# A change to a kernel

A Trainium2 kernel in raw Bass. Each change is traced through the code before it is run; then its result is given, and at the end why.

## The inputs

From the reference program:

~~~python
kernel_name = 'mk_vit_tower_d1_tok_img256_r4_82aa3e'
~~~

The reference program's inputs, by name, type and shape:

~~~text
x: float32 [2, 64, 64, 64]
L0_tok_conv1_w: float32 [16, 64]
L0_tok_conv1_b: float32 [16]
L0_tok_bn_gamma: float32 [16]
L0_tok_bn_beta: float32 [16]
L0_tok_bn_mean: float32 [16]
L0_tok_bn_var: float32 [16]
L0_tok_conv2_w: float32 [9, 16]
L0_tok_conv2_b: float32 [9]
L0_attn_edge_index: int32 [2, 16384]
L0_attn_Wq: float32 [64, 64]
L0_attn_bq: float32 [64]
L0_attn_Wk: float32 [64, 64]
L0_attn_bk: float32 [64]
L0_attn_Wv: float32 [64, 64]
L0_attn_bv: float32 [64]
L0_attn_Wo: float32 [64, 64]
L0_attn_bo: float32 [64]
L0_attn_gamma: float32 [64]
L0_attn_beta: float32 [64]
L0_ffn_Wr: float32 [64, 8]
L0_ffn_br: float32 [8]
L0_ffn_W1: float32 [8, 64, 128]
L0_ffn_b1: float32 [8, 128]
L0_ffn_W2: float32 [8, 128, 64]
L0_ffn_b2: float32 [8, 64]
L0_ffn_gamma: float32 [64]
L0_ffn_beta: float32 [64]
~~~

## The kernel

This version passes the check below. Parts that the changes do not touch are left out, as marked.

~~~python
from contextlib import ExitStack
import concourse.bass as bass
from concourse import mybir
ALU = mybir.AluOpType
ACT = mybir.ActivationFunctionType
AX = mybir.AxisListType.X
F32 = mybir.dt.float32
BF16 = mybir.dt.bfloat16
FP16 = mybir.dt.float16
I32 = mybir.dt.int32
U32 = mybir.dt.uint32
P = 128
# ... lines 13 to 18 left out
):
    B, C, IH, IW = x.shape
    CR = conv1_w.shape[0]
    KK = conv2_w.shape[0]
    D = IW
    N = C * IH
    EDGES = edge_index.shape[1]
    NODES = 512
    H = 8
    DH = D // H
    HEADS = B * H
    NE, _, HID = W1.shape
    TOPK = 2
    CAPACITY = float(-(-B * N * 5 // (4 * NE)))
    TILE = 512
    TILES = N // TILE
# ... lines 35 to 37 left out
    CHUNKS = EDGES // P
    GROUP = 16
# ... lines 40 to 42 left out
    Q_PART = [0, 0, 1, 1, 0, 2, 1, 2]
    K_PART = [0, 1, 0, 1, 2, 0, 2, 1]
    MAXROW = DH * len(Q_PART)
    KROWS = MAXROW + 3
    HPR = HEADS // 2
    MB = NODES // P
    with ExitStack() as ctx:
        def sb(name, shape, dt=F32):
            return ctx.enter_context(nc.sbuf_tensor(name, shape, dt))
        def sem(name):
            return ctx.enter_context(nc.semaphore(name))
# ... lines 54 to 57 left out
        q_stack = region_a[:, :].bitcast(BF16).rearrange("p (h n) -> p h n", h=HEADS)
        k_stack = region_b[:, :].bitcast(BF16).rearrange("p (h n) -> p h n", h=HEADS)
# ... lines 60 to 71 left out
        probs = region_c[:, 0:3 * 8 * TILE].rearrange("p (r g m n) -> p r g m n", r=3, g=4, m=2)
        pv_sb = region_c[:, QK0:QK0 + 2 * TILE].rearrange("p (q n) -> p q n", q=2)
# ... lines 74 to 94 left out
        mask_t = sb("mask_t", [P, MB, NODES], BF16)
        mask_n = sb("mask_n", [P, MB, NODES], BF16)
# ... lines 97 to 103 left out
        id_f = sb("id_f", [P, P])
        id_b = sb("id_b", [P, P], BF16)
# ... lines 106 to 108 left out
        sel_v = sb("sel_v", [P, D])
        sel_d = sb("sel_d", [P, D])
# ... lines 111 to 113 left out
        bn_col = sb("bn_col", [B * CR, 5])
        bn_tmp = sb("bn_tmp", [B * CR, 4])
# ... lines 116 to 127 left out
        ones_b = sb("ones_b", [HEADS * MB, 2, P], BF16)
        edge_ncol = sb("edge_ncol", [P, CHUNKS])
        edge_nval = sb("edge_nval", [P, CHUNKS])
        zb = sb("zb", [P, 4])
        sq = sb("sq", [P, 2, TILE])
# ... lines 133 to 141 stand in the diff
        rt = sb("rt", [B, 96])
        rt_idx = sb("rt_idx", [B, 8], U32)
        eye2 = sb("eye2", [B, B])
        ones2 = sb("ones2", [B, P])
# ... lines 146 to 149 left out
        w2_sel = sb("w2_sel", [P, B * TOPK, D])
        w2_mean = sb("w2_mean", [P, B * TOPK])
        w2_c = sb("w2_c", [P, B * TOPK, D])
        b1_sel = sb("b1_sel", [P, B * TOPK])
        b2_sel = sb("b2_sel", [P, TOPK])
        b2_mix = sb("b2_mix", [P, 1])
        c3b = sb("c3b", [P, 1])
# ... lines 157 to 211 stand in the diff
        def scalar_chunks(c):
            return sum(by_scalar(k) for k in range(c + 1))
        def head_of(u, hp, g):
            return 8 * u + 2 * g + hp
        BATCHES = [range(0, 4), range(4, TILES)]
# ... lines 217 to 225 left out
        def _(sp):
            sp.dma_start(edges[:, :, :], edge_index.rearrange("r (p c) -> p r c", p=P)).then_inc(S["edges_in"], 16)
            sp.wait_ge(S["zeroed"], 1)
            for b in range(B):
                sp.dma_start(w1_bd[C * b:C * b + C, CR * b:CR * b + CR],
# ... lines 231 to 238 stand in the diff
                             x[b].rearrange("c h w -> (c h) w").rearrange("(t p) w -> p t w", p=P))\
                    .then_inc(S["xtok_in"], 16)
            for n, w in enumerate((Wq, Wk, Wv, Wo)):
                for b in range(B):
                    sp.dma_start(qkvo[D * b:D * b + D, n, D * b:D * b + D], w).then_inc(S["weights_in"], 16)
            for n, v in enumerate((bq, bk, bv, bo, attn_gamma, attn_beta, ffn_gamma, ffn_beta)):
                sp.dma_start(cols[:, n:n + 1], cols_of(v, [[0, B], [1, D], [1, 1]])).then_inc(S["weights_in"], 16)
            sp.dma_start(bv_bc[:, :], cols_of(bv, [[0, P], [0, B], [1, D]])).then_inc(S["weights_in"], 16)
            sp.dma_start(wr_st[:, :], cols_of(Wr, [[0, B], [NE, D], [1, NE]])).then_inc(S["weights_in"], 16)
            sp.dma_start(br_bc[:, :], cols_of(br, [[0, B], [1, NE]])).then_inc(S["weights_in"], 16)
            sp.wait_ge(S["late_consts"], 1)
            sp.wait_ge(S["conv1_done"], TILES)
            for n in range(MAXROW, KROWS):
                sp.dma_start(q_stack[n:n + 1, :, :], ones_b[:, 0, :]).then_inc(S["stacks_in"], 16)
            sp.wait_ge(S["turned"], TILES)
            for n in range(MAXROW, KROWS):
                sp.dma_start(k_stack[n:n + 1, :, :], ones_b[:, 1, :]).then_inc(S["stacks_in"], 16)
            sp.wait_ge(S["qk_split"], 1)
            for n in range(3):
                sp.dma_start(part_dram[n].rearrange("q p n -> p q n"), qk_part[:, n, :, :]).then_inc(S["parts_out"], 16)
            sp.wait_ge(S["parts_out"], 48)
            for u in range(len(Q_PART)):
# ... lines 261 to 269 stand in the diff
                e = expert_of(sp, n)
                sp.dma_start(w1_sel[o, n, :], W1[bass.ds(e, 1), :, :].rearrange("e d f -> (e d) f"))\
                    .then_inc(w1_in[n], 16)
            for t in range(TILES):
                if t in BATCHES[-1]:
                    sp.wait_ge(S["o_copied_late"], t - BATCHES[-1][0] + 1)
                else:
                    sp.wait_ge(S["o_copied"], t + 1)
                for b in range(B):
                    sp.dma_start(out[b].rearrange("(t p) d -> p t d", p=P)[:, 4 * t:4 * t + 4, :],
                                 o_tok[:, 4 * t:4 * t + 4, D * b:D * b + D]).then_inc(S["stored"], 16)
            sp.wait_ge(S["stored"], 16 * B * TILES)
        @block.gpsimd
        def _(pool):
            steps = [0]
            def then(ins):
                steps[0] += 1
                ins.then_inc(S["chain_g"], 1)
                pool.wait_ge(S["chain_g"], steps[0])
            def diagonal(view, base, pattern):
                then(pool.affine_select(out=view, in_=view, compare_op=ALU.not_equal, fill=1.0, base=base,
                                        pattern=pattern, channel_multiplier=1))
# ... lines 292 to 310 left out
            pool.tensor_tensor(cent_m[:, :], id_f[:, :], mean_m[:, :], ALU.subtract).then_inc(S["consts_ready"], 1)
            then(pool.memset(ones_b[:, 0, :], 0.0))
            pool.memset(ones_b[:, 1, :], 1.0).then_inc(S["late_consts"], 1)
            vp = v_pad[:, :, :].rearrange("p m (g h o d) -> p m g h o d", h=2, o=4, d=DH)
            then(pool.memset(v_pad[:, :, :], 0.0))
            for m in range(MB):
                then(pool.memset(vp[:, m, :, 0, 1, :], 1.0))
                then(pool.memset(vp[:, m, :, 1, 3, :], 1.0))
            for m in (sel_v, sel_d, id_b, eye2, selb):
                then(pool.memset(m[:], 0.0))
            then(pool.memset(ones2[:, :], 1.0))
            diagonal(id_b[:, :], 0, [[-1, P]])
            diagonal(eye2[:, :], 0, [[-1, B]])
            for b in range(B):
                diagonal(selb[:, D * b:D * b + D], -b, [[0, D]])
            for m, off in ((sel_v, 0), (sel_d, DH)):
                diagonal(m[:, :].rearrange("p (g d) -> p g d", d=DH), -off, [[-2 * DH, D // DH], [-1, DH]])
            then(pool.memset(w1_sel[:, :, :], 0.0))
            pool.memset(msum[:, :], 0.0).then_inc(S["late_consts"], 1)
            for n in range(3 * TILES):
                pool.wait_ge(S["products"], n + 1)
                pool.tensor_tensor(prod[:, n % 4, 0, :], prod[:, n % 4, 0, :], prod[:, n % 4, 1, :], ALU.add)\
                    .then_inc(S["prod_half"], 1)
# ... lines 334 to 348 stand in the diff
                    .then_inc(S["b2_in"], 16)
            for t in range(TILES):
                pool.wait_ge(S["z3_ready"], t + 1)
                if t >= 4:
                    pool.wait_ge(S["var3_done"], t - 3)
                pool.tensor_tensor(sq3[:, t % 4, :], z3[:, tile_of(t)], z3[:, tile_of(t)], ALU.mult)\
                    .then_inc(S["sq3_ready"], 1)
        @block.vector
        def _(dve):
            steps = [0]
            def link(ins):
                steps[0] += 1
                ins.then_inc(S["chain_v"], 1)
                dve.wait_ge(S["chain_v"], steps[0])
# ... lines 363 to 365 left out
            for m in (id_f, mean_m, shift_m):
# ... lines 367 to 370 left out
            dve.wait_ge(S["edges_in"], 16)
# ... lines 372 to 374 left out
            nc.vector.tensor_scalar(edge_val[:, :], edge_hi[:, :], float(FIELD - 1), 1.0, ALU.mult, ALU.add)
            link(nc.vector.scalar_tensor_tensor(edge_col[:, :], edge_hi[:, :], -float(NODES // 2), edge_col[:, :],
                                                ALU.mult, ALU.add))
            nc.vector.tensor_scalar(edge_nval[:, :], edge_hi[:, :], -float(FIELD - 1), -1.0, ALU.mult, ALU.add)
            nc.vector.tensor_scalar(edge_ncol[:, :], edge_col[:, :], -1.0, None, ALU.mult).then_inc(S["edges_ready"], 1)
# ... lines 380 to 385 left out
            def onehots(chunks):
                for c in chunks:
                    k = c % GROUP
                    if c >= GROUP:
                        dve.wait_ge(S["chunk_counted"], c - GROUP + 1)
                    if not by_scalar(c):
                        nc.vector.tensor_scalar(col_hot[:, k, :], iota[:, 0:NODES // 2], edge_col[:, c:c + 1],
                                                edge_val[:, c:c + 1], ALU.is_equal, ALU.mult)
                    nc.vector.tensor_scalar(row_hot[:, k, :], iota[:, :], edge_row[:, c:c + 1], None, ALU.is_equal)\
# ... lines 395 to 408 stand in the diff
                nc.vector.tensor_tensor(
                    wd_t[:, w * n:w * n + w, :, :].rearrange("p t b k -> p t (b k)"),
                    ps[:, 4 + n, 0:w * B * KK].rearrange("p (t m) -> p t m", m=B * KK),
                    bass.AP(c2b_bc, 0, [[B * KK, P], [0, w], [1, B * KK]]), ALU.add).then_inc(S["wd_ready"], 1)
            dve.wait_ge(S["weights_in"], 16 * WEIGHT_DMAS)
            link(nc.vector.tensor_reduce(wo_mean[:, :], qkvo[:, 3, :], AX, ALU.add))
            nc.vector.tensor_copy(ccols[:, 0:1], cols[:, 3:4])
            nc.vector.tensor_copy(ccols[:, 2:3], cols[:, 7:8])
            link(nc.vector.tensor_scalar(wo_mean[:, :], wo_mean[:, :], 1.0 / D, None, ALU.mult))
            for b in range(B):
                o = slice(D * b, D * b + D)
                nc.vector.tensor_scalar(wo_c[o, o], qkvo[o, 3, o], wo_mean[o, 0:1], None, ALU.subtract)
            nc.vector.tensor_tensor(ccols[:, 1:2], cols[:, 5:6], cols[:, 7:8], ALU.add).then_inc(S["woc_ready"], 1)
            def weights(part):
# ... lines 423 to 432 left out
            def product(n):
# ... lines 434 to 436 left out
                nc.vector.tensor_tensor(
# ... lines 438 to 440 left out
                    ALU.mult).then_inc(S["products"], 1)
            def norm1(t):
                dve.wait_ge(S["rstd_ready"], t + 1)
                nc.vector.scalar_tensor_tensor(a1[:, tile_of(t)], ps[:, 2, :], zb[:, 2:3],
                                               rstd[:, t % 2, :], ALU.add, ALU.mult).then_inc(S["a1_ready"], 1)
            def split_qk(part):
# ... lines 447 to 458 left out
                elif part == 3:
# ... lines 460 to 464 left out
                    for hp in range(2):
                        nc.vector.tensor_tensor(vp[:, :, :, hp, 2 * hp, :], vs[:, :, :, hp, :],
                                                bass.AP(bv_bc, hp * DH, [[P, P], [0, MB], [2 * DH, HPR], [1, DH]]),
                                                ALU.add).then_inc(S["vpad_ready"], 1)
            def decode_mask():
                merge(GROUPS - 1)
                dve.wait_ge(S["counts_merged"], GROUPS)
                link(nc.vector.tensor_scalar(cnt, cnt_acc, FIELD - 1, None, ALU.bitwise_and))
                nc.vector.tensor_scalar(mask_t[:, 0:2, :], cnt.rearrange("p (a n) -> p a n", a=2),
                                        0.0, MASKED, ALU.is_equal, ALU.mult).then_inc(S["mask_ready"], 1)
                nc.vector.tensor_scalar(mask_t[:, 2:4, :], cnt_acc.rearrange("p (a n) -> p a n", a=2),
                                        float(FIELD), MASKED, ALU.is_lt, ALU.mult).then_inc(S["mask_ready"], 1)
            dve.wait_ge(S["wds_ready"], 6)
            dve.wait_ge(S["x_ready"], TILES)
            for s in range(TILES + 1):
                for j in range(3):
                    n = 3 * s + j
                    if s < TILES:
                        product(n)
                    if j == 0 and s >= 2:
                        norm1(s - 2)
                    if s < TILES:
                        onehots(beside_product(n))
# ... lines 488 to 494 stand in the diff
                dve.wait_ge(S["zr_ready"], k + 1)
                link(nc.vector.scalar_tensor_tensor(tnorm[:, 0, :], ps[:, norm_bank(k), :], zb[:, 1:2] if t == 0 else zb[:, 0:1],
                                                    rstd[:, 0, :], ALU.add, ALU.mult))
                nc.vector.scalar_tensor_tensor(h1[:, tile_of(t)], tnorm[:, 0, :], cols[:, 4:5], hb[:, tile_of(t)],
                                               ALU.mult, ALU.add).then_inc(S["h1_ready"], 1)
            def norm2(k):
                t = (k + 1) % TILES
                dve.wait_ge(S["r2_ready"], k + 1)
                link(nc.vector.scalar_tensor_tensor(a2[:, tile_of(t)], ps[:, norm_bank(k), :], zb[:, 3:4], rstd[:, 1, :],
                                                    ALU.add, ALU.mult))
                nc.vector.tensor_reduce(a2_sum[:, t:t + 1], a2[:, tile_of(t)], AX, ALU.add).then_inc(S["a2_ready"], 1)
            def norms(kind, k):
                if kind == "v":
# ... lines 508 to 529 stand in the diff
                link(nc.vector.reciprocal(att[o, :], ps[d, 6 + u, :]))
                nc.vector.tensor_tensor(att[o, :], ps[o, 6 + u, :], att[o, :], ALU.mult).then_inc(S["att_ready"], 1)
# ... lines 532 to 540 stand in the diff
                    attended(0)
            norm_z(LAST - 2)
            take_pv(1)
            attended(1)
            for kind, k in BEHIND:
                norms(kind, k)
            dve.wait_ge(S["a2_ready"], TILES)
            link(nc.vector.tensor_reduce(mcol[:, :], a2_sum[:, :], AX, ALU.add))
            nc.vector.tensor_copy(msum[0:D, 0:1], mcol[0:D, :])
            nc.vector.tensor_copy(msum[D:P, 1:2], mcol[D:P, :]).then_inc(S["ms_ready"], 1)
            lg, e1, rw, ld, v8 = (rt[:, 8 * k:8 * k + 8] for k in range(5))
            sc = [rt[:, 48 + k:49 + k] for k in range(8)]
            def softmax(src, tmp, dst, s_max, s_sum, turn):
                link(nc.vector.tensor_reduce(s_max, src, AX, ALU.max))
                nc.vector.tensor_scalar(s_max, s_max, -1.0, None, ALU.mult).then_inc(S["rt_step"], 1)
                dve.wait_ge(S["rt_exp"], turn)
                link(nc.vector.tensor_reduce(s_sum, tmp, AX, ALU.add))
                link(nc.vector.reciprocal(s_sum, s_sum))
                return nc.vector.tensor_scalar(dst, tmp, s_sum, None, ALU.mult)
# ... lines 560 to 571 left out
            nc.vector.tensor_scalar(sc[4], v8[:, 0:1], -1.0, None, ALU.mult).then_inc(S["rt_step"], 1)
# ... lines 573 to 582 left out
            dve.wait_ge(S["w2_in"], 16 * B * TOPK)
            link(nc.vector.tensor_reduce(w2_mean[:, :], w2_sel[:, :, :], AX, ALU.add))
            link(nc.vector.tensor_scalar(w2_mean[:, :], w2_mean[:, :], 1.0 / D, None, ALU.mult))
            for n in range(B * TOPK):
                last = nc.vector.tensor_scalar(w2_c[:, n, :], w2_sel[:, n, :], w2_mean[:, n:n + 1], wb4[:, n:n + 1],
                                               ALU.subtract, ALU.mult)
            last.then_inc(S["w2c_ready"], 1)
            dve.wait_ge(S["b2_in"], 16 * B * TOPK)
            link(nc.vector.tensor_tensor(b2_sel[:, :], b2_sel[:, :], wcol[:, :], ALU.mult))
            nc.vector.tensor_reduce(b2_mix[:, :], b2_sel[:, :], AX, ALU.add).then_inc(S["b2m_ready"], 1)
# ... lines 593 to 599 left out
            def finish(t):
                dve.wait_ge(S["r3_ready"], t + 1)
                link(nc.vector.tensor_tensor(tnorm[:, t % 2, :], z3[:, tile_of(t)], rstd3[:, t % 4, :], ALU.mult))
                nc.vector.scalar_tensor_tensor(h1[:, tile_of(t)], tnorm[:, t % 2, :], cols[:, 6:7], h1[:, tile_of(t)],
                                               ALU.mult, ALU.add).then_inc(S["o_ready"], 1)
# ... lines 605 to 613 left out
            for n, t in enumerate(late):
                mix(t)
                if n < len(early):
                    give(early[n])
            for t in late:
                finish(t)
# ... lines 620 to 625 stand in the diff
                ins.then_inc(S["chain_a"], 1)
                act.wait_ge(S["chain_a"], steps[0])
            def hot_columns(chunks):
                for c in chunks:
                    if by_scalar(c):
                        k, n = c % GROUP, scalar_chunks(c)
                        act.wait_ge(S["chunk_counted"], c - GROUP + 1)
                        if n > 2:
                            act.wait_ge(S["cols_hot"], n - 2)
                        nc.scalar.activation(hot_tmp[:, n % 2, :], iota[:, 0:NODES // 2], ACT.Square,
                                             bias=edge_ncol[:, c:c + 1]).then_inc(S["hot_squared"], 1)
                        act.wait_ge(S["hot_squared"], n)
# ... lines 638 to 644 stand in the diff
                act.wait_ge(S["chunk_counted"], GROUP * (g + 1))
                if g >= 1:
                    act.wait_ge(S["counts_merged"], g)
# ... lines 648 to 650 left out
            for t in range(TILES):
                act.wait_ge(S["conv1_done"], t + 1)
                nc.scalar.activation(y_relu[:, tile_of(t)], ps[0:B * CR, 4 + t % 2, :], ACT.Relu,
                                     bias=bn_tmp[:, 3:4], scale=bn_tmp[:, 2:3]).then_inc(S["relu_done"], 1)
            copy_counts(0)
            xp = x_pad.rearrange("p (c h) -> p c h", h=PAD)
            for t in range(TILES):
# ... lines 658 to 668 left out
            def rsqrt(src, ln, dst, var_sem, n, out_sem):
                act.wait_ge(S[var_sem], n)
                link(nc.scalar.activation(ln, src, ACT.Ln, bias=EPS))
                nc.scalar.activation(dst, ln, ACT.Exp, scale=-0.5).then_inc(S[out_sem], 1)
            act.wait_ge(S["woc_ready"], 1)
            act.wait_ge(S["edges_ready"], 1)
            act.wait_ge(S["iota_ready"], 1)
            hot_columns(beside_product(0))
            for s in range(TILES + 1):
                for j in range(3):
# ... lines 679 to 694 left out
                    if s >= 1 and j == 2:
                        t = s - 1
                        if t >= 2:
                            act.wait_ge(S["a1_ready"], t - 1)
# ... lines 699 to 704 left out
                if s == TILES:
                    for n in range(MB):
                        act.wait_ge(S["mask_turned"], n + 1)
                        nc.scalar.activation(mask_n[:, n, :], ps[:, 6 + n % 2, 0:256].bitcast(BF16), ACT.Copy)\
                            .then_inc(S["mask_n_ready"], 1)
            def z_square(k):
# ... lines 711 to 713 left out
                nc.scalar.activation(sq[:, 0, :], ps[:, norm_bank(k), :], ACT.Square, bias=zb[:, 1:2] if k == LAST else zb[:, 0:1])\
# ... lines 715 to 725 left out
            def c_rsqrt(k):
                if k >= 1:
                    act.wait_ge(S["a2_ready"], k)
                    act.wait_ge(S["r2_ready"], k)
# ... lines 730 to 750 stand in the diff
                act.wait_ge(S["rt_step"], turn + 1)
                nc.scalar.activation(rt[:, 8:16], rt[:, 0:8], ACT.Exp, bias=rt[:, 48 + 2 * turn:49 + 2 * turn])\
                    .then_inc(S["rt_exp"], 1)
            act.wait_ge(S["rt_step"], 3)
            nc.scalar.activation(rt[:, 56:58], rt[:, 32:34], ACT.Exp, bias=rt[:, 52:53]).then_inc(S["rt_exp"], 1)
# ... lines 756 to 763 stand in the diff
                for n in range(B * TOPK):
                    act.wait_ge(S["up_done"], B * TOPK * t + n + 1)
                    if t >= 2:
                        act.wait_ge(S["down_done"], t - 1)
                    nc.scalar.activation(hid[:, t % 2, n, :], ps[:, n, :], ACT.Gelu, bias=b1_sel[:, n:n + 1])\
# ... lines 769 to 785 left out
        def _(pe):
            def count(chunks):
                for c in chunks:
                    g, k = c // GROUP, c % GROUP
                    if k == 0 and g >= 2:
                        pe.wait_ge(S["counts_copied"], g - 1)
                    pe.wait_ge(S["onehot"], c + 1)
                    if by_scalar(c):
                        pe.wait_ge(S["cols_hot"], scalar_chunks(c))
                    for j in range(2):
# ... lines 796 to 802 stand in the diff
                if t >= 2:
# ... lines 804 to 810 stand in the diff
                last = pe.matmul(ps[:, 4 + n, B * KK * k:B * KK * k + B * KK], y_relu[:, P * t:P * t + P], c2_bd[:, :],
                                 start=True, stop=True)
                if k == 15:
                    last.then_inc(S["conv2_done"], 1)
            pe.wait_ge(S["xtok_in"], 32)
            pe.wait_ge(S["ident_ready"], 1)
            for t in range(4 * TILES):
                if t % 4 == 0 and t >= 16:
                    pe.wait_ge(S["x_ready"], t // 4 - 3)
                last = pe.transpose(ps[:, (t // 4) % 4, P * (t % 4):P * (t % 4) + P], x_tok[:, t, :], id_f[:, :])
                if t % 4 == 3:
                    last.then_inc(S["turned"], 1)
            pe.wait_ge(S["wd_ready"], 2)
            pe.wait_ge(S["consts_ready"], 1)
            pe.wait_ge(S["x_ready"], TILES)
            for j in range(3):
                for h2 in range(2):
                    n = 2 * j + h2
                    for b in range(B):
                        last = pe.matmul(
# ... lines 831 to 834 left out
                    last.then_inc(S["regrouped"], 1)
            pe.wait_ge(S["woc_ready"], 1)
            pe.transpose(ps[:, 3, 0:P], qkvo[:, 2, :], id_f[:, :]).then_inc(S["wvt_done"], 1)
# ... lines 838 to 846 left out
            for s in range(TILES + 1):
                if 2 <= s < TILES:
                    if s == QKV_STEP + 1:
                        pe.wait_ge(S["qk_ready"], 2)
                    elif s == QKV_STEP + 2:
                        pe.wait_ge(S["vpad_ready"], 2)
                    else:
                        pe.wait_ge(S["hb_ready"], s - 1)
                for j in range(3):
# ... lines 856 to 863 left out
                    if s >= 1 and j == 0:
# ... lines 865 to 867 left out
                        else:
                            pe.wait_ge(S["a1_ready"], t)
# ... lines 870 to 879 left out
                    if s == QKV_STEP and j == 2:
                        pe.wait_ge(S["a1_ready"], 1)
# ... lines 882 to 885 left out
                    if s == QKV_STEP + 1 and j == 0:
                        for m in range(MB):
                            last = pe.matmul(ps[:, 0, P * m:P * m + P], a1[:, P * m:P * m + P], qkvo[:, 2, :],
                                             start=True, stop=True)
                        last.then_inc(S["qkv_done"], 1)
                if s == TILES:
                    pe.wait_ge(S["mask_diag"], MB)
                    pe.wait_ge(S["late_consts"], 2)
                    for n in range(MB):
                        if n >= 2:
                            pe.wait_ge(S["mask_n_ready"], n - 1)
                        for m in range(MB):
                            last = pe.transpose(ps[:, 6 + n % 2, 64 * m:64 * m + 64].bitcast(BF16),
                                                mask_t[:, m, P * n:P * n + P], id_b[:, :])
                        last.then_inc(S["mask_turned"], 1)
            def z_project(k):
                t, bank = (k + 1) % TILES, norm_bank(k)
                if 1 <= k < LAST - 1:
                    pe.wait_ge(S["a2_ready"], k)
                if t == 0:
                    pe.matmul(ps[:, bank, :], cent_m[:, :], a1[:, tile_of(t)], start=True, stop=False)
                    pe.wait_ge(S["att_ready"], B)
                    pe.matmul(ps[:, bank, :], wo_c[:, :], att, start=False, stop=True).then_inc(S["z_done"], 1)
                else:
                    pe.matmul(ps[:, bank, :], m3[:, :], a1[:, tile_of(t)], start=True, stop=True)\
                        .then_inc(S["z_done"], 1)
            def z_var(k):
                pe.wait_ge(S["zsq_ready"], k + 1)
                if 1 <= k < LAST - 1:
# ... lines 915 to 917 left out
            def c_project(k):
                pe.wait_ge(S["h1_ready"], k + 1)
                pe.matmul(ps[:, norm_bank(k), :], cent_m[:, :], h1[:, tile_of((k + 1) % TILES)], start=True, stop=True)\
                    .then_inc(S["c1_done"], 1)
            def c_var(k):
                pe.wait_ge(S["c1sq_ready"], k + 1)
                pe.wait_ge(S["zr_ready"], k + 1)
                pe.matmul(ps[:, norm_bank(k) + 1, :], mean_m[:, :], sq[:, 1, :], start=True, stop=True)\
# ... lines 926 to 954 stand in the diff
                        last = pe.matmul(ps[32 * g:32 * g + 32, 6 + u, :],
                                         v_pad[:, 2 * half + m, 32 * head:32 * head + 32], probs[:, r % 3, g, m, :],
# ... lines 957 to 991 stand in the diff
            for kind, k in BEFORE_GATHER:
                norms(kind, k)
            gather(1)
            for kind, k in BEHIND:
                norms(kind, k)
# ... lines 997 to 1011 left out
            def down(t):
# ... lines 1013 to 1015 left out
                for s in range(TOPK):
                    for b in range(B):
                        last = pe.matmul(ps[D * b:D * b + D, 4 + t % 2, :], w2_c[:, b * TOPK + s, :],
                                         hid[:, t % 2, b * TOPK + s, :], start=(s == 0), stop=(s == TOPK - 1),
                                         skip_group_check=True)
                last.then_inc(S["down_done"], 1)
            def var3(t):
# ... lines 1023 to 1025 left out
                if t in BATCHES[-1]:
                    pe.wait_ge(S["gelu_done"], B * TOPK * TILES)
                pe.matmul(ps[:, var3_bank(t), :], mean_m[:, :], sq3[:, t % 4, :], start=True, stop=True)\
                    .then_inc(S["var3_done"], 1)
            def turn_back(t):
# ... lines 1031 to 1037 left out
                for k in range(4):
                    last = pe.transpose(ps[:, 6 + t % 2, P * k:P * k + P], h1[:, TILE * t + P * k:TILE * t + P * k + P],
                                        id_f[:, :])
                last.then_inc(S["o_turned"], 1)
# ... lines 1042 to 1067 left out
def kernel(**inputs):
# ... lines 1069 to 1074 left out
    for name in _INS:
        a = _np.ascontiguousarray(inputs[name])
        arrays[f"in_{name}_dram"] = a
        args.append(nc.dram_tensor(f"in_{name}_dram", a.shape, _mybir.dt.from_np(a.dtype), kind="ExternalInput").ap())
    for i, (shape, dtype) in enumerate(_OUTS):
        dt = _mybir.dt.from_np(_np.dtype(dtype))
        args.append(nc.dram_tensor(f"out_{i}_dram", shape, dt, kind="ExternalOutput").ap())
# ... lines 1082 to 1086 left out
~~~

## The check

Each version is built for the chip and then run in the instruction-level simulator with its race detector on. The run must end, and the outputs must be finite and agree with the reference within bounds. A version can fail by a data race, a semaphore race, a deadlock, NaN or inf, wrong values, a read of memory that it has not written, or a refusal by the build. The simulator fills memory that was never written with NaN and refuses most reads of bytes that still belong to an earlier tile.

## Change 1, to the kernel above

~~~diff
--- before.py
+++ after.py
@@ -133,9 +133,9 @@
         lnv = sb("lnv", [P, 2, TILE])
         rstd = sb("rstd", [P, 2, TILE])
         nmax = sb("nmax", [P, HEADS, MB])
-        nm = sb("nm", [HEADS * MB, P])
-        nm_res = sb("nm_res", [HEADS * MB, P])
-        nm_part = sb("nm_part", [HEADS * MB, 3, P], BF16)
+        nm = sb("nm", [H * MB, P])
+        nm_res = sb("nm_res", [H * MB, P])
+        nm_part = sb("nm_part", [H * MB, 3, P], BF16)
         a2_sum = sb("a2_sum", [P, TILES])
         msum = sb("msum", [P, 2])
         mcol = sb("mcol", [P, 1])
@@ -157,55 +157,63 @@
         ps = ctx.enter_context(nc.psum_tensor("ps", [P, 8, TILE], F32))
         part_dram = nc.dram_tensor("part_dram", (3, 2, P, TILE), BF16, kind="Internal").ap()
         names = """zeroed chain_v chain_a chain_g iota_ready ident_ready consts_ready late_consts
-            edges_in edges_ready xchan_in xtok_in conv_in weights_in
+            edges_in edges_ready xchan_in xtok_in conv_in bn_in weights_in
             onehot hot_squared cols_hot chunk_counted counts_copied counts_merged mask_ready mask_diag mask_turned mask_n_ready
             bn_exp bn_ready conv1_done relu_done conv2_done wd_ready regrouped wds_ready turned x_ready
             woc_ready wvt_done wvt_ready m3_done m3_ready
             products prod_half prod_added prod_used hb_ready cent_done sq_ready var_done rstd_ready a1_ready
             qkv_done qk_ready qk_split parts_out stacks_in vpad_ready
-            s_done s_maxed nmax_turned nm_split nm_in
+            s_done s_maxed nmax_turned nm_split
             st_done exp_done pv_used pv_copied normed_sums gathered att_ready
             z_done zsq_ready zvar_done zr_ready h1_ready c1_done c1sq_ready var2_done r2_ready a2_ready
             ms_ready lg_done rt_step rt_exp rt_pe w_bc_done topw idx_ready b1_in b2_in w2_in w2c_ready b2m_ready c3_done c3_ready
             up_done gelu_done down_done z3_ready sq3_ready var3_done r3_ready o_ready o_turned o_copied o_copied_late stored""".split()
         S = {n: sem(n) for n in names}
+        nm_in = [sem(f"nm_in_{u}") for u in range(B)]
         w1_in = [sem(f"w1_in_{n}") for n in range(B * TOPK)]
         def cols_of(dram, pattern):
             return bass.AP(dram.tensor, dram.offset, pattern)
         def tile_of(t):
             return slice(TILE * t, TILE * t + TILE)
-        CONV_DMAS = 2 * B + 6
+        CONV_DMAS = 2 * B + 1
         WEIGHT_DMAS = 4 * B + 8 + 3
         STACK_DMAS = 2 * (len(Q_PART) + KROWS - MAXROW)
         SLOTS = [(kind, k) for k in range(TILES) for kind in "zvcw"]
         ROUNDS = [(u, hp, half) for u in range(2) for hp in range(2) for half in range(2)]
-        def beside(steps, slots, every, lag=0):
+        def beside(steps, slots, lag=0):
             plan = []
-            for n in range(steps):
-                k = n - lag - every // 2
-                if k >= 0 and k % every == 0 and k // every < len(slots):
-                    plan.append(("norm", slots[k // every]))
-                plan.append(("step", n))
+            for n, step in enumerate(steps):
+                plan.append(step)
+                plan += [("norm", slot) for k, slot in enumerate(slots)
+                         if n == 2 + k * (len(steps) - 4) // len(slots) + lag]
             return plan
-        S_SLOTS, S_EVERY = 8, 7
-        MIDDLE = [("z", S_SLOTS // 4), ("v", S_SLOTS // 4)]
-        T_SLOTS, T_EVERY = 10, 6
-        PLAN_S = (HEADS * MB, SLOTS[0:S_SLOTS], S_EVERY)
-        PLAN_T = (HEADS * MB, SLOTS[S_SLOTS + 2:S_SLOTS + 2 + T_SLOTS], T_EVERY)
-        assert S_SLOTS + 2 + T_SLOTS == 4 * (TILES - 3)
-        S_BANKS = 4
+        PAIRS = HEADS * MB // 2
+        WIDE = PAIRS // 2 + 4
+        NARROW_T = 2 * (PAIRS - WIDE)
+        STEPS = [("maxima", p) for p in range(PAIRS // 2 + 1)] + [("turn", 0)]
+        STEPS += [("maxima", p) for p in range(PAIRS // 2 + 1, WIDE)]
+        for p in range(WIDE, PAIRS):
+            STEPS += [("maxima", p)] + [("weights", 2 * (p - WIDE) + k) for k in range(2)]
+        STEPS += [("turn", 1)] + [("weights", n) for n in range(NARROW_T, 2 * PAIRS)]
+        PLAN = (STEPS, SLOTS[0:4 * (TILES - 3)])
+        def maxima_bank(p):
+            return 2 + (2 * (p % 2) if p < WIDE else 0)
+        def weights_bank(n):
+            return 4 + n % 2 if n < NARROW_T else 2 + n % 4
         PV_STEP, GATHER_STEP = HEADS * MB // 2 + 6, HEADS * MB // 2 + 12
         LAST = TILES - 1
         BEFORE_PV = [("z", LAST - 2), ("v", LAST - 2)]
         BEFORE_GATHER = [("c", LAST - 2)]
-        BEHIND = [("z", LAST - 1), ("w", LAST - 2), ("v", LAST - 1), ("z", LAST), ("c", LAST - 1), ("v", LAST),
-                  ("w", LAST - 1), ("c", LAST), ("w", LAST)]
+        BEHIND = [("z", LAST - 1), ("w", LAST - 2), ("v", LAST - 1), ("z", LAST), ("v", LAST), ("c", LAST - 1),
+                  ("c", LAST), ("w", LAST), ("w", LAST - 1)]
         def norm_bank(k):
             return {LAST - 1: 2, LAST: 4}.get(k, 0)
-        EARLY = 24
+        FIRST, EARLY = 4, 24
+        COUNT_STEPS = 3 * TILES - 4
+        MASK_STEP = COUNT_STEPS + 1
         def beside_product(n):
             def bound(m):
-                return min(CHUNKS, EARLY + (CHUNKS - EARLY) * m // (3 * TILES - 1))
+                return min(CHUNKS, EARLY + (CHUNKS - EARLY) * m // COUNT_STEPS)
             return range(bound(n), bound(n + 1))
         def by_scalar(c):
             return c >= EARLY and c % 2 == 1
@@ -231,8 +239,6 @@
                              conv1_w.rearrange("o c -> c o")).then_inc(S["conv_in"], 16)
                 sp.dma_start(c2_bd[CR * b:CR * b + CR, KK * b:KK * b + KK],
                              conv2_w.rearrange("k o -> o k")).then_inc(S["conv_in"], 16)
-            for n, v in enumerate((conv1_b, bn_gamma, bn_beta, bn_mean, bn_var)):
-                sp.dma_start(bn_col[:, n:n + 1], cols_of(v, [[0, B], [1, CR], [1, 1]])).then_inc(S["conv_in"], 16)
             sp.dma_start(c2b_bc[:, :], cols_of(conv2_b, [[0, P], [0, B], [1, KK]])).then_inc(S["conv_in"], 16)
             for b in range(B):
                 sp.dma_start(x_tok.rearrange("p t (b d) -> p t b d", b=B)[:, :, b, :],
@@ -261,9 +267,11 @@
                 for which, stack, part in ((0, q_stack, Q_PART[u]), (1, k_stack, K_PART[u])):
                     sp.dma_start(stack[DH * u:DH * u + DH, :, :],
                                  part_dram[part, which].rearrange("(h d) n -> d h n", d=DH)).then_inc(S["stacks_in"], 16)
-            sp.wait_ge(S["nm_split"], 1)
-            for n in range(3):
-                sp.dma_start(q_stack[MAXROW + n:MAXROW + n + 1, :, :], nm_part[:, n, :]).then_inc(S["nm_in"], 16)
+            for u in range(B):
+                sp.wait_ge(S["nm_split"], u + 1)
+                for n in range(3):
+                    sp.dma_start(q_stack[MAXROW + n:MAXROW + n + 1, H * u:H * u + H, :], nm_part[:, n, :])\
+                        .then_inc(nm_in[u], 16)
             sp.wait_ge(S["idx_ready"], 1)
             for n in range(B * TOPK):
                 o = slice(D * (n // TOPK), D * (n // TOPK) + D)
@@ -334,15 +342,17 @@
                 pool.wait_ge(S["prod_half"], n + 1)
                 pool.tensor_tensor(prod[:, n % 4, 0, :], prod[:, n % 4, 0, :], prod[:, n % 4, 2, :], ALU.add)\
                     .then_inc(S["prod_added"], 1)
-            pool.wait_ge(S["mask_ready"], 2)
-            for m in range(MB):
-                pool.affine_select(out=mask_t[:, m, :], in_=mask_t[:, m, :], compare_op=ALU.not_equal, fill=0.0,
-                                   base=P * m, pattern=[[-1, NODES]], channel_multiplier=1)\
-                    .then_inc(S["mask_diag"], 1)
+                if n == MASK_STEP + 1:
+                    pool.wait_ge(S["mask_ready"], 2)
+                    for m in range(MB):
+                        pool.affine_select(out=mask_t[:, m, :], in_=mask_t[:, m, :], compare_op=ALU.not_equal, fill=0.0,
+                                           base=P * m, pattern=[[-1, NODES]], channel_multiplier=1)\
+                            .then_inc(S["mask_diag"], 1)
             pool.wait_ge(S["idx_ready"], 1)
             experts = [expert_of(pool, n) for n in range(B * TOPK)]
             for n, e in enumerate(experts):
-                pool.dma_start(b1_sel[:, n:n + 1], b1[bass.ds(e, 1), :].rearrange("e f -> f e")).then_inc(S["b1_in"], 16)
+                pool.dma_start(w2_sel[:, n, :], W2[bass.ds(e, 1), :, :].rearrange("e f d -> (e f) d"))\
+                    .then_inc(S["w2_in"], 16)
             for n, e in enumerate(experts):
                 o = slice(D * (n // TOPK), D * (n // TOPK) + D)
                 pool.dma_start(b2_sel[o, n % TOPK:n % TOPK + 1], b2[bass.ds(e, 1), :].rearrange("e d -> d e"))\
@@ -395,14 +405,15 @@
                         .then_inc(S["onehot"], 1)
                     if k == GROUP // 2 and c >= GROUP:
                         merge(c // GROUP - 1)
-            onehots(range(0, EARLY // 3))
-            dve.wait_ge(S["conv_in"], 16 * CONV_DMAS)
+            onehots(range(0, FIRST))
+            dve.wait_ge(S["bn_in"], 16 * 5)
             dve.wait_ge(S["bn_exp"], 1)
             link(nc.vector.tensor_tensor(bn_tmp[:, 2:3], bn_col[:, 1:2], bn_tmp[:, 1:2], ALU.mult))
             link(nc.vector.tensor_tensor(bn_tmp[:, 0:1], bn_col[:, 0:1], bn_col[:, 3:4], ALU.subtract))
             nc.vector.scalar_tensor_tensor(bn_tmp[:, 3:4], bn_tmp[:, 0:1], bn_tmp[:, 2:3], bn_col[:, 2:3],
                                            ALU.mult, ALU.add).then_inc(S["bn_ready"], 1)
-            onehots(range(EARLY // 3, EARLY))
+            onehots(range(FIRST, EARLY))
+            dve.wait_ge(S["conv_in"], 16 * CONV_DMAS)
             for n in range(2):
                 dve.wait_ge(S["conv2_done"], n + 1)
                 w = IH // 4
@@ -488,7 +499,8 @@
                     if s == 0 and j < 2:
                         weights(j)
                     split_qk(n - 3 * (QKV_STEP + 1))
-            decode_mask()
+                    if n == MASK_STEP:
+                        decode_mask()
             norm1(TILES - 1)
             def norm_z(k):
                 t = (k + 1) % TILES
@@ -508,22 +520,16 @@
                     norm_z(k)
                 if kind == "w":
                     norm2(k)
-            for what, n in beside(*PLAN_S, lag=3):
-                if what == "norm":
-                    norms(*n)
-                    continue
-                dve.wait_ge(S["s_done"], n + 1)
-                nc.vector.tensor_reduce(nmax[:, n // MB, n % MB:n % MB + 1], ps[:, 2 + n % S_BANKS, :], AX, ALU.max)\
-                    .then_inc(S["s_maxed"], 1)
-            dve.wait_ge(S["nmax_turned"], 1)
-            link(nc.vector.tensor_scalar(nm[:, :], ps[0:HEADS * MB, 6, 0:P], -1.0, None, ALU.mult))
-            link(nc.vector.tensor_copy(nm_part[:, 0, :], nm[:, :]))
-            link(nc.vector.tensor_tensor(nm_res[:, :], nm[:, :], nm_part[:, 0, :], ALU.subtract))
-            link(nc.vector.tensor_copy(nm_part[:, 1, :], nm_res[:, :]))
-            link(nc.vector.tensor_tensor(nm[:, :], nm_res[:, :], nm_part[:, 1, :], ALU.subtract))
-            nc.vector.tensor_copy(nm_part[:, 2, :], nm[:, :]).then_inc(S["nm_split"], 1)
-            for kind, k in MIDDLE:
-                norms(kind, k)
+            def split_maxima(u):
+                dve.wait_ge(S["nmax_turned"], u + 1)
+                if u >= 1:
+                    dve.wait_ge(nm_in[u - 1], 48)
+                link(nc.vector.tensor_scalar(nm[:, :], ps[0:H * MB, 7, 0:P], -1.0, None, ALU.mult))
+                link(nc.vector.tensor_copy(nm_part[:, 0, :], nm[:, :]))
+                link(nc.vector.tensor_tensor(nm_res[:, :], nm[:, :], nm_part[:, 0, :], ALU.subtract))
+                link(nc.vector.tensor_copy(nm_part[:, 1, :], nm_res[:, :]))
+                link(nc.vector.tensor_tensor(nm[:, :], nm_res[:, :], nm_part[:, 1, :], ALU.subtract))
+                nc.vector.tensor_copy(nm_part[:, 2, :], nm[:, :]).then_inc(S["nm_split"], 1)
             def attended(u):
                 o, d = slice(D * u, D * u + D), slice(D * (1 - u), D * (1 - u) + D)
                 dve.wait_ge(S["gathered"], u + 1)
@@ -532,9 +538,16 @@
             def take_pv(u):
                 dve.wait_ge(S["pv_used"], len(ROUNDS) // B * (u + 1))
                 nc.vector.tensor_copy(pv_sb[:, u, :], ps[:, 6 + u, :]).then_inc(S["pv_copied"], 1)
-            for what, n in beside(*PLAN_T):
+            for what, n in beside(*PLAN, lag=2):
                 if what == "norm":
                     norms(*n)
+                elif what == "turn":
+                    split_maxima(n)
+                elif what == "maxima":
+                    h, nb = 2 * n // MB, 2 * n % MB
+                    dve.wait_ge(S["s_done"], n + 1)
+                    nc.vector.tensor_reduce(nmax[:, h, nb:nb + 2], ps[:, maxima_bank(n):maxima_bank(n) + 2, :], AX,
+                                            ALU.max).then_inc(S["s_maxed"], 1)
                 elif n == PV_STEP:
                     take_pv(0)
                 elif n == GATHER_STEP:
@@ -620,6 +633,8 @@
         @block.scalar
         def _(act):
             act.dma_start(x_chan, x.rearrange("b c h w -> (b c) (h w)")).then_inc(S["xchan_in"], 16)
+            for n, v in enumerate((conv1_b, bn_gamma, bn_beta, bn_mean, bn_var)):
+                act.dma_start(bn_col[:, n:n + 1], cols_of(v, [[0, B], [1, CR], [1, 1]])).then_inc(S["bn_in"], 16)
             steps = [0]
             def link(ins):
                 steps[0] += 1
@@ -638,7 +653,7 @@
                         nc.scalar.activation(col_hot[:, k, :], hot_tmp[:, n % 2, :], ACT.Relu, bias=edge_val[:, c:c + 1],
                                              scale=edge_nval[:, c:c + 1]).then_inc(S["cols_hot"], 1)
             nc.scalar.preload_act_table_set(NORM_SET)
-            act.wait_ge(S["conv_in"], 16 * CONV_DMAS)
+            act.wait_ge(S["bn_in"], 16 * 5)
             link(nc.scalar.activation(bn_tmp[:, 0:1], bn_col[:, 4:5], ACT.Ln, bias=EPS))
             nc.scalar.activation(bn_tmp[:, 1:2], bn_tmp[:, 0:1], ACT.Exp, scale=-0.5).then_inc(S["bn_exp"], 1)
             def copy_counts(g):
@@ -730,21 +745,16 @@
                 rsqrt(ps[:, norm_bank(k) + 1, :], lnv[:, 1, :], rstd[:, 1, :], "var2_done", k + 1, "r2_ready")
             def norms(kind, k):
                 {"z": z_square, "v": z_rsqrt, "c": c_square, "w": c_rsqrt}[kind](k)
-            for what, n in beside(*PLAN_S):
+            for what, n in beside(*PLAN):
                 if what == "norm":
                     norms(*n)
-            for kind, k in MIDDLE:
-                norms(kind, k)
-            for what, n in beside(*PLAN_T):
-                if what == "norm":
-                    norms(*n)
-                    continue
-                r, g, m = n // 8, n % 8 // 2, n % 2
-                act.wait_ge(S["st_done"], n + 1)
-                if r >= 3:
-                    act.wait_ge(S["pv_used"], r - 2)
-                nc.scalar.activation(probs[:, r % 3, g, m, :], ps[:, 2 + n % S_BANKS, :], ACT.Exp, scale=float(DH) ** -0.5)\
-                    .then_inc(S["exp_done"], 1)
+                elif what == "weights":
+                    r, g, m = n // 8, n % 8 // 2, n % 2
+                    act.wait_ge(S["st_done"], n + 1)
+                    if r >= 3:
+                        act.wait_ge(S["pv_used"], r - 2)
+                    nc.scalar.activation(probs[:, r % 3, g, m, :], ps[:, weights_bank(n), :], ACT.Exp,
+                                         scale=float(DH) ** -0.5).then_inc(S["exp_done"], 1)
             for kind, k in BEFORE_PV + BEFORE_GATHER + BEHIND:
                 norms(kind, k)
             for turn in range(2):
@@ -756,8 +766,7 @@
             act.wait_ge(S["idx_ready"], 1)
             for n in range(B * TOPK):
                 e = expert_of(act, n)
-                act.dma_start(w2_sel[:, n, :], W2[bass.ds(e, 1), :, :].rearrange("e f d -> (e f) d"))\
-                    .then_inc(S["w2_in"], 16)
+                act.dma_start(b1_sel[:, n:n + 1], b1[bass.ds(e, 1), :].rearrange("e f -> f e")).then_inc(S["b1_in"], 16)
             nc.scalar.preload_act_table(ACT.Gelu)
             act.wait_ge(S["b1_in"], 16 * B * TOPK)
             def gelu(t):
@@ -796,7 +805,7 @@
                         last = pe.matmul(ps[:, 6 - 2 * (g % 2) + j, :], col_hot[:, k, P * j:P * j + P], row_hot[:, k, :],
                                          start=(k == 0), stop=(k == GROUP - 1))
                     last.then_inc(S["chunk_counted"], 1)
-            count(range(0, EARLY // 3))
+            count(range(0, FIRST))
             pe.wait_ge(S["xchan_in"], 16)
             pe.wait_ge(S["conv_in"], 16 * CONV_DMAS)
             for t in range(TILES):
@@ -804,7 +813,7 @@
                     pe.wait_ge(S["relu_done"], t - 1)
                 pe.matmul(ps[0:B * CR, 4 + t % 2, :], w1_bd[:, :], x_chan[:, tile_of(t)],
                           start=True, stop=True).then_inc(S["conv1_done"], 1)
-            count(range(EARLY // 3, GROUP))
+            count(range(FIRST, GROUP))
             pe.wait_ge(S["relu_done"], TILES)
             for t in range(IH // 2):
                 n, k = t // 16, t % 16
@@ -926,29 +935,32 @@
                     .then_inc(S["var2_done"], 1)
             def norms(kind, k):
                 {"z": z_project, "v": z_var, "c": c_project, "w": c_var}[kind](k)
-            pe.wait_ge(S["a1_ready"], TILES)
-            pe.wait_ge(S["mask_n_ready"], MB)
-            pe.wait_ge(S["stacks_in"], 16 * STACK_DMAS)
-            for what, n in beside(*PLAN_S):
-                if what == "norm":
-                    norms(*n)
-                    continue
-                h, nb = n // MB, n % MB
-                if n >= S_BANKS:
-                    pe.wait_ge(S["s_maxed"], n - S_BANKS + 1)
-                pe.matmul(ps[:, 2 + n % S_BANKS, :], q_stack[0:KROWS, h, P * nb:P * nb + P], k_stack[0:KROWS, h, :],
-                          start=True, stop=False)
-                pe.matmul(ps[:, 2 + n % S_BANKS, :], id_b[:, :], mask_n[:, nb, :], start=False, stop=True)\
-                    .then_inc(S["s_done"], 1)
-            pe.wait_ge(S["s_maxed"], HEADS * MB)
-            pe.wait_ge(S["vpad_ready"], 2)
-            pe.transpose(ps[0:HEADS * MB, 6, 0:P], nmax[:, :, :].rearrange("p h m -> p (h m)"), id_f[:, :])\
-                .then_inc(S["nmax_turned"], 1)
+            def scores(p):
+                if 2 <= p < WIDE:
+                    pe.wait_ge(S["s_maxed"], p - 1)
+                elif p >= WIDE:
+                    pe.wait_ge(S["s_maxed"], p - 1 if p == WIDE else p)
+                for n in range(2 * p, 2 * p + 2):
+                    h, nb, bank = n // MB, n % MB, maxima_bank(p) + n % 2
+                    pe.matmul(ps[:, bank, :], q_stack[0:KROWS, h, P * nb:P * nb + P], k_stack[0:KROWS, h, :],
+                              start=True, stop=False)
+                    last = pe.matmul(ps[:, bank, :], id_b[:, :], mask_n[:, nb, :], start=False, stop=True)
+                last.then_inc(S["s_done"], 1)
+            def turn_maxima(u):
+                pe.wait_ge(S["s_maxed"], PAIRS // B * (u + 1))
+                pe.transpose(ps[0:H * MB, 7, 0:P], nmax[:, H * u:H * u + H, :].rearrange("p h m -> p (h m)"), id_f[:, :])\
+                    .then_inc(S["nmax_turned"], 1)
+            def gather(u):
+                pe.wait_ge(S["pv_copied"], u + 1)
+                o, d = slice(D * u, D * u + D), slice(D * (1 - u), D * (1 - u) + D)
+                pe.matmul(ps[d, 6 + u, :], sel_d[:, :], pv_sb[:, u, :], start=True, stop=True, skip_group_check=True)
+                pe.matmul(ps[o, 6 + u, :], sel_v[:, :], pv_sb[:, u, :], start=True, stop=True, skip_group_check=True)\
+                    .then_inc(S["gathered"], 1)
             def weigh(r):
                 u, hp, half = ROUNDS[r]
                 pe.wait_ge(S["exp_done"], 8 * (r + 1))
-                if r == 0:
-                    pe.wait_ge(S["nm_split"], 1)
+                if r % 4 == 0:
+                    pe.wait_ge(S["nm_split"], u + 1)
                 for m in range(2):
                     for g in range(4):
                         head = head_of(u, hp, g)
@@ -957,35 +969,35 @@
                                          start=(hp == 0 and half == 0 and m == 0), stop=(hp == 1 and half == 1 and m == 1),
                                          skip_group_check=True)
                 last.then_inc(S["pv_used"], 1)
-            for kind, k in MIDDLE:
-                norms(kind, k)
-            def gather(u):
-                pe.wait_ge(S["pv_copied"], u + 1)
-                o, d = slice(D * u, D * u + D), slice(D * (1 - u), D * (1 - u) + D)
-                pe.matmul(ps[d, 6 + u, :], sel_d[:, :], pv_sb[:, u, :], start=True, stop=True, skip_group_check=True)
-                pe.matmul(ps[o, 6 + u, :], sel_v[:, :], pv_sb[:, u, :], start=True, stop=True, skip_group_check=True)\
-                    .then_inc(S["gathered"], 1)
-            first = True
-            for what, n in beside(*PLAN_T):
-                if what == "norm":
-                    norms(*n)
-                    continue
-                if first:
-                    pe.wait_ge(S["nm_in"], 48)
-                    first = False
+            def turned_scores(n):
                 r, g, m = n // 8, n % 8 // 2, n % 2
                 u, hp, half = ROUNDS[r]
                 head = head_of(u, hp, g)
-                if n >= S_BANKS:
-                    pe.wait_ge(S["exp_done"], n - S_BANKS + 1)
+                if n % (PAIRS) == 0:
+                    pe.wait_ge(nm_in[u], 48)
+                if n == 0:
+                    pe.wait_ge(S["s_maxed"], WIDE)
+                if n == NARROW_T:
+                    pe.wait_ge(S["s_maxed"], PAIRS)
+                if 2 <= n < NARROW_T:
+                    pe.wait_ge(S["exp_done"], n - 1)
+                if n >= NARROW_T:
+                    pe.wait_ge(S["exp_done"], n - 3)
                 o = slice(P * (2 * half + m), P * (2 * half + m) + P)
-                pe.matmul(ps[:, 2 + n % S_BANKS, :], k_stack[0:KROWS, head, o], q_stack[0:KROWS, head, :], start=True, stop=False)
-                pe.matmul(ps[:, 2 + n % S_BANKS, :], id_b[:, :], mask_t[:, 2 * half + m, :], start=False, stop=True)\
+                pe.matmul(ps[:, weights_bank(n), :], k_stack[0:KROWS, head, o], q_stack[0:KROWS, head, :],
+                          start=True, stop=False)
+                pe.matmul(ps[:, weights_bank(n), :], id_b[:, :], mask_t[:, 2 * half + m, :], start=False, stop=True)\
                     .then_inc(S["st_done"], 1)
                 if n % 8 == 3 and r >= 1:
                     weigh(r - 1)
                 if n == PV_STEP + 3:
                     gather(0)
+            pe.wait_ge(S["mask_n_ready"], MB)
+            pe.wait_ge(S["stacks_in"], 16 * STACK_DMAS)
+            pe.wait_ge(S["vpad_ready"], 2)
+            for what, n in beside(*PLAN):
+                {"norm": lambda slot: norms(*slot), "maxima": scores, "turn": turn_maxima,
+                 "weights": turned_scores}[what](n)
             for kind, k in BEFORE_PV:
                 norms(kind, k)
             weigh(len(ROUNDS) - 1)
~~~

### Trace

1. Hunks in order.
- `nm`, `nm_res`, `nm_part` shrink to `H * MB` partitions.
- Names: `bn_in` added, `nm_in` becomes two semaphores, `CONV_DMAS` = 2B+1; `beside`, `STEPS`, `maxima_bank`, `weights_bank` replace the two plans; `BEHIND` is reordered; `FIRST`, `COUNT_STEPS`, `MASK_STEP` are new.
- Sync: the batch-norm DMAs leave; the `nm_part` DMAs go in two halves.
- Pool: the mask diagonal moves into the product loop; Pool loads `w2_sel`.
- DVE: `FIRST`, `bn_in`, `decode_mask` at `MASK_STEP`, `split_maxima`, paired maxima.
- ACT: `bn_col` DMAs, `bn_in`, the single plan, `b1_sel` DMAs.
- PE: `FIRST`, `scores`, `turn_maxima`, `turned_scores`; the wait on `a1_ready` for `TILES` goes.

2. Sizes. The diagonal selects and `qkvo[D * b...]` fit B=2, D=64. The old assertion `S_SLOTS + 2 + T_SLOTS == 4 * (TILES - 3)` gives 20, so TILES=8. H=8, DH=8, HEADS=16, MB=4. PAIRS=32, WIDE=20, NARROW_T=24, LAST=7. STEPS has 17+1+3+36+1+40 = 98 entries. Slot 19 falls at 2+94*19//20 = 91, or 93 with lag 2, so all 20 slots (k=0 to 4) are placed.

3. Setup counts. `conv_in` receives 2+2+1 = 5 DMAs and `CONV_DMAS` is 5. `bn_in` receives 5, waited as `16 * 5` by ACT and DVE, the only printed readers of `bn_col`. PE still waits `conv_in` before conv1. These close.

4. `nm_part[:, n, :]` is 32x128 = 4096 elements; `q_stack[row, H*u:H*u+H, :]` is 8x512 = 4096. Does the u=0 DMA write heads that scores still read? `turn_maxima(0)` waits `s_maxed` 16, which covers n=0 to 31, heads 0 to 7; later scores use heads 8 to 15. Before reusing `nm_part`, `split_maxima(1)` waits `nm_in[0]` 48. Closed.

5. Score banks. Pairs alternate banks 2-3 and 4-5 up to p=19. p=2 waits `s_maxed` 1; p=19 waits 18; p=20 (bank 2, last used by p=18) waits 19; p=21 waits 21. Weights n=0 (bank 4, last used by p=19) waits `s_maxed` 20. n=2 waits `exp_done` 1; n=23 waits 22. n=24 returns to bank 2 after `s_maxed` 32; n=26 (bank 4, last used by n=22) waits `exp_done` 23, and n=27 waits 24. n=63 waits 60, which covers n=59. The banks close.

6. Bank 7: `turn_maxima(1)` waits `s_maxed` 32, which DVE reaches only after `split_maxima(0)` read it. `weigh(4)` writes bank 7 after `nm_split` 2. Does PE stall at weights 0 on `nm_in[0]`? DVE reaches turn 0 after maxima 16, all of which PE has issued, and Sync follows `nm_split`. No cycle.

7. Mask. COUNT_STEPS = 20 and MASK_STEP = 21: `beside_product(19)` ends at CHUNKS, so `decode_mask` follows the last onehots. Pool's select runs at n=22, after `mask_ready` 2, and signals `mask_diag`, which PE awaits. The ACT `copy_counts` placement is left out, so it is not judged.

8. Removed `pe.wait_ge(S["a1_ready"], TILES)`: `norm1(7)` reads `ps[:, 2, :]`, and `scores(0)` writes banks 2 and 3. What orders them? PE's printed wait is `a1_ready` t with t=7. `mask_n_ready` comes from ACT after its step s=8 work, and sixteen transposes with four copies stand between; DVE's `norm1(7)` needs only `rstd_ready` 8. No printed edge from `norm1(7)` to `scores(0)` exists; lines 856 to 885 of PE are only partly visible. The Trainium skill's PSUM page wants different engines kept apart by bank and quadrant. In time, the handoffs of the mask turn leave `norm1(7)` a wide lead. This is a possible race, left open.

9. BEHIND is now z6, w5, v6, z7, v7, c6, c7, w7, w6. Formerly w6 preceded c7 and w7. ACT runs `norms` in this order, so `c_rsqrt(7)` precedes `c_rsqrt(6)`. Its lines are `act.wait_ge(S["a2_ready"], k)` and `act.wait_ge(S["r2_ready"], k)`, both with k=7.

10. Who raises `r2_ready`? Each `c_rsqrt` once, through `rsqrt(..., "var2_done", k + 1, "r2_ready")`. Those before w7 are w0 to w4 (plan) and w5, which is 6 increments. Who raises `a2_ready`? `norm2(k)` on DVE, once each, after `dve.wait_ge(S["r2_ready"], k + 1)`. norm2(0) to norm2(5) give 6. DVE's order is the same list, so its next is `norm2(7)`, waiting `r2_ready` 8.

11. Could another engine release it? ACT needs `a2_ready` 7 and holds 6; DVE needs `r2_ready` 8 and holds 6. PE can run c_var(7) and c_var(6) or wait, but raises neither semaphore. `norm2(6)` lies behind `norm2(7)` on DVE, and `c_rsqrt(6)` behind `c_rsqrt(7)` on ACT. The cycle is closed on every schedule. The final `dve.wait_ge(S["a2_ready"], TILES)` confirms eight increments in all, one per norm2.

12. `c_square(7)` now also precedes `c_var(6)`, although both use `sq[:, 1, :]`. Its waits are left out. If it waits for c_var(6), ACT stops there instead, since PE's c_var(6) lies after c_var(7), which waits `c1sq_ready` 8. Either way the stop is a deadlock.

13. Expert loads: `w2_sel` gets 4 DMAs on `w2_in` from Pool, `b1_sel` 4 on `b1_in` from ACT; both readers wait `16 * B * TOPK`. Closed.

14. Weighing: the bank 2 ordering of step 8 is only possible and rests partly on unseen lines. The inversion of w7 and w6 is certain: ACT waits for a count that only its own later instruction enables. The forecast is that the run reaches the tail of the norms and then stops in a deadlock.

Verdict before the run: it deadlocks (chance of passing: 3 in 100).

### Result

The version failed with a data race.

~~~text
PsumBankConflict: PSUM bank conflict (core 0): PE WRITE(ps) and the earlier DVE READ(ps) both use PSUM bank 2, partitions 0-31, and nothing orders them: the earlier instruction is DVE instruction #289 and engine PE is only synchronized with DVE instructions through #288.
Prior Instruction I-1027 : DVE TensorScalarPtr wait:S[rstd_ready]>=8 out=[dt.float32@a1_set+3584:[[4096, 128], [1, 512]]] in=[dt.float32@ps_set+1024:[[4096, 128], [1, 512]], dt.float32@zb_set+2:[[4, 128], [1, 1]], dt.float32@rstd_set+512:[[1024, 128], [1, 512]]] op0=AluOpType.add reverse0=False op1=AluOpType.mult reverse1=False apply_transpose=False is_tensor_scalar_addr=False is_scalar_tensor_tensor=True is_tensor_tensor_scan=False negate_second_output=False  update:S[a1_ready]++1
Current Instruction I-2948 :  PE Matmult wait:S[vpad_ready]>=2 out=[dt.float32@ps_set+1024:[[4096, 128], [1, 512]]] in=[dt.bfloat16@region_b_set:[[8192, 67], [1, 512]], dt.bfloat16@region_a_set:[[8192, 67], [1, 128]]] start_tensor_calc=True stop_tensor_calc=False tile_size=(128, 128) tile_position=(0, 0) 
~~~

## Trying a fix

Step 8: I-2948 is PE's first `scores(0)` matmul into bank 2; I-1027, DVE #289, is `norm1(7)`. PE is synchronized only through #288, so `a1_ready` 8 must return. Steps 9 to 11 add the `BEHIND` deadlock: w6 must precede w7, and c7 too, for `sq`.

~~~diff
--- before.py
+++ after.py
@@ -206,5 +206,5 @@
         BEFORE_GATHER = [("c", LAST - 2)]
         BEHIND = [("z", LAST - 1), ("w", LAST - 2), ("v", LAST - 1), ("z", LAST), ("v", LAST), ("c", LAST - 1),
-                  ("c", LAST), ("w", LAST), ("w", LAST - 1)]
+                  ("w", LAST - 1), ("c", LAST), ("w", LAST)]
         def norm_bank(k):
             return {LAST - 1: 2, LAST: 4}.get(k, 0)
@@ -993,4 +993,5 @@
                 if n == PV_STEP + 3:
                     gather(0)
+            pe.wait_ge(S["a1_ready"], TILES)
             pe.wait_ge(S["mask_n_ready"], MB)
             pe.wait_ge(S["stacks_in"], 16 * STACK_DMAS)
~~~

`norm1(7)` precedes DVE's plan and raises the eighth `a1_ready`, so PE's wait closes the bank 2 race without a cycle. With w6 before c7 and w7, each `a2_ready` and `r2_ready` count is reachable. The retained v7 before c6 is the main risk: `z_rsqrt(7)` rewrites `rstd[:, 0, :]`, and its left-out waits likely cover `norm_z(6)`. Other left-out lines may hide a further race; passing remains more likely. Chance of passing: 77 in 100.

The patched version passed the check.

The run confirms that both hunks together pass; it tested neither alone, and nothing was run on a chip. The restored wait cures the bank conflict, giving up only overlap of `norm1(7)` with `scores(0)`; it could stand inside `scores(0)`. That w6 must precede "c7 too, for `sq`" is a guess: w6 after c7 but before w7 would do if the left-out lines of `c_square(7)` wait for `var2_done` 7.

## Why change 1 failed

The deciding rule, that PE and DVE must not touch one bank and quadrant unordered, is in the message and the Trainium skill's PSUM page. Before the change, `pe.wait_ge(S["a1_ready"], TILES)` kept the score matmuls behind DVE's last read of the bank. On a chip an actual overlap would raise an error and could spoil data, but the mask turn probably gives the DVE read a lead, which was not measured, so harm there is unclear (not run).

The trace in hindsight. Step 8 found the exact pair and the missing edge, then left it open because "the handoffs of the mask turn leave `norm1(7)` a wide lead". Time is no edge, and the checker asks for no overlap in time. The message settles what the lines left out could not show.

Step 14 then ranked by certainty of the deadlock instead of by which is met first: the bank conflict comes at `scores(0)`, long before `BEHIND`. Its forecast that the run reaches the tail of the norms is false, and so is its verdict as to how this run fails.

Steps 9 to 11 still hold from the code. The patched version puts ("w", LAST - 1) back before ("w", LAST), so it lacks that cycle; that the failing version would hang there is not run.

To carry over. When a change removes a wait in front of the first write to a PSUM bank, look for another path of semaphore edges, direct or through a third engine, from the last access by each other engine to the same bank and quadrant. Without one the check reports a conflict, however early that access runs.
